# A change to a kernel

A Trainium2 kernel in Tile. Each change is traced through the code before it is run; then its result is given, and at the end why.

## The inputs

From the reference program:

~~~python
kernel_name = 'mk_gnn_preln_d2_gnn_r8_4cfd62'
~~~

The reference program's inputs, by name, type and shape:

~~~text
x: float32 [6250, 128]
src: int32 [200000]
dst: int32 [200000]
edge_attr_64: float32 [200000, 64]
edge_weight: float32 [200000]
L0_gnn_We1: float32 [64, 128]
L0_gnn_be1: float32 [128]
L0_gnn_We2: float32 [128, 128]
L0_gnn_be2: float32 [128]
L0_gnn_Wt: float32 [1, 128]
L0_gnn_bt: float32 [128]
L0_gnn_Wn1: float32 [256, 128]
L0_gnn_bn1: float32 [128]
L0_gnn_Wn2: float32 [128, 128]
L0_gnn_bn2: float32 [128]
L1_gnn_W1: float32 [128, 128]
L1_gnn_b1: float32 [128]
L1_gnn_W2: float32 [128, 128]
L1_gnn_b2: float32 [128]
~~~

## The kernel

This version passes the check below. Parts that the changes do not touch are left out, as marked.

~~~python
import math
from contextlib import ExitStack
import concourse.bass as bass
import concourse.tile as tile
from concourse import mybir
F32 = mybir.dt.float32
F16 = mybir.dt.float16
I32 = mybir.dt.int32
U8 = mybir.dt.uint8
AF = mybir.ActivationFunctionType
OP = mybir.AluOpType
AX = mybir.AxisListType
PSUM = bass.MemoryType.PSUM
DRAM = bass.MemoryType.DRAM
P = 128
GT = 4
LD = 2
EPS = 1e-5
CLAMPED = "clamped to this range on chip"
SE, SW = 192, 384
LC = 200
STEP = 7
MOST = 255
# ... lines 24 to 30 stand in the diff
        0.925, 0.95, 0.98)
CUTS_B = (0.35, 0.6, 0.8, 0.93)
Z = 4.5
def spread_of(m, z=Z):
    return m * (1.0 - 1.0 / (9 * m) + z / (3.0 * math.sqrt(m))) ** 3
class Piece:
    def __init__(self, lo, hi, groups, wmax):
        self.lo, self.hi, self.groups, self.wmax = lo, hi, groups, wmax
        self.next_lo = None
class Plan:
    def __init__(self, n_nodes, n_edges):
        self.n_nodes, self.n_edges = n_nodes, n_edges
        self.ET = ET = (n_edges + P - 1) // P
        r = self.reach
        self.groups = [(t, min(GT, ET - t), r(t, min(GT, ET - t))) for t in range(0, ET, GT)]
        self.NG = len(self.groups)
        self.wmax = max(w for _, _, w in self.groups)
        limit = int(KEEP * ET)
        early = min(EARLY, limit // 3)
        blocks, cur, used, t = [], [], 0, 0
        while True:
            n = 1
            while n < 8 and r(t, n + 1) <= CAP:
                n += 1
            w = r(t, n)
            if used + w > SE:
                left, o = SE - used, 0
                for i, (t0, n0, w0) in enumerate(cur):
                    w1 = w0 + left // len(cur) + (1 if len(cur) - i <= left % len(cur) else 0)
                    cur[i] = (t0, n0, w1, o)
                    o += w1
                blocks.append(cur)
                cur, used = [], 0
                if t >= early:
                    break
            cur.append((t, n, w))
# ... lines 67 to 70 left out
        while t < limit:
            b0, cur = t, []
            while True:
                n = 1
                while n < 8 and r(t, n + 1) <= CAP:
                    n += 1
                w = r(t, n)
                if cur and self.span(b0, t - b0) + 1 + w > SW:
                    break
                cur.append((t, n, w, None))
                t += n
            blocks.append(cur)
        self.TA = t
        self.blocks = blocks
        self.agroups = [(t, n, w) for b in blocks for t, n, w, _ in b]
        self.NA = len(self.agroups)
        self.awmax = max(w for _, _, w in self.agroups)
        self.bgroups = [(t, min(GT, ET - t), r(t, min(GT, ET - t))) for t in range(self.TA, ET, GT)]
        self.NBG = len(self.bgroups)
        top = (n_nodes + P - 1) // P * P
        self.p0 = self.pieces(self.groups, [int(c * self.NG) for c in CUTS])
# ... lines 92 to 99 left out
        self.CA = self.bhi[-1] + SW
# ... lines 101 to 103 left out
        self.o_a = self.NG
# ... lines 105 to 127 left out
    def pieces(self, groups, cuts):
        cuts = sorted({0, len(groups)} | {c for c in cuts if 0 < c < len(groups)})
        out = []
        for c0, c1 in zip(cuts[:-1], cuts[1:]):
# ... lines 132 to 134 left out
            w = max(w for _, _, w in groups[c0:c1])
# ... lines 136 to 145 left out
    def tables(self):
        import numpy as np
        late = np.zeros((1, self.TA), np.float32)
        for t, n, w in self.agroups[self.ND - 1:]:
            late[0, t:t + n - 1] = -1
        lim = np.array([[w - 1 for _, _, w in self.runs[0] + self.runs[1]]], np.float32)
# ... lines 152 to 158 left out
        for i in range(self.NA):
            regs[1, self.o_a + i] = self.bhi[self.NE] if i < self.ND else SW - self.awmax
# ... lines 161 to 170 left out
    def bases(self, dst):
# ... lines 172 to 181 left out
        for o, gs in ((0, self.groups), (self.o_a, self.agroups), (self.o_b, self.bgroups)):
            for i, (t, _, _) in enumerate(gs):
# ... lines 184 to 196 left out
def build(tc, a, out, n_nodes, n_edges):
    nc = tc.nc
    pl = Plan(n_nodes, n_edges)
    NT = (n_nodes + P - 1) // P
    NTF = n_nodes // P
    NREM = n_nodes - NTF * P
    ET, NG, NA, NBG, TA = pl.ET, pl.NG, pl.NA, pl.NBG, pl.TA
# ... lines 204 to 211 left out
    NBL = len(pl.blocks)
    HB = (NT + 1) // 2
    ONE = 512 // NT
    with ExitStack() as ctx:
        consts = ctx.enter_context(tc.tile_pool(name="consts", bufs=1))
        dram = ctx.enter_context(tc.tile_pool(name="dram", bufs=1, space=DRAM))
        gtab = dram.tile([n_nodes, 3 * 64], F32, name="gtab")
        htab = dram.tile([n_nodes, 2 * P], F16, name="htab")
        x1d = dram.tile([n_nodes, P], F32, name="x1d")
        wide = [SE if i < pl.NE else SW for i in range(NBL)]
        cnt = [dram.tile([P, NT * wide[i]], F16 if i < pl.NE else U8, name=f"cnt{i}") for i in range(NBL)]
        part = [dram.tile([P, SW], F32, name=f"part{i}") for i in range(NBL)]
        XB = [0] * NBL
# ... lines 225 to 229 left out
        def row_ap(ap, off, parts, n):
            return bass.AP(tensor=ap.tensor, offset=ap.offset + off, ap=[[0, parts], [1, n]])
# ... lines 232 to 244 left out
        iotah = consts.tile([P, NI], F16, name="iotah")
        iotapf = consts.tile([P, 1], F32, name="iotapf")
        ident = consts.tile([P, P], F32, name="ident")
        identh = consts.tile([P, P], F16, name="identh")
        onesh = consts.tile([P, P], F16, name="onesh")
        dl = consts.tile([P, ET], F16, name="dl")
        dl2 = consts.tile([P, ET], F16, name="dl2")
        key = consts.tile([P, TA], F32, name="key")
        key2 = consts.tile([P, TA], F16, name="key2")
# ... lines 254 to 261 left out
        for t, n, w in pl.agroups:
            width.update((u, w) for u in range(t, t + n))
        def lead(bp):
            cuts = [0] + list(range(NG, NR, 400)) + [NR]
            wid = max(b - a for a, b in zip(cuts[:-1], cuts[1:]))
            for c0, c1 in zip(cuts[:-1], cuts[1:]):
# ... lines 268 to 273 left out
                if c0 == 0:
                    kb = keys(bp, 0)
                    next(kb)
# ... lines 277 to 311 left out
        def keys(bp, c):
            t0, t1 = c * LC, min((c + 1) * LC, ET)
            n, m = t1 - t0, max(0, min(t1, TA) - t0)
# ... lines 315 to 337 left out
            while u < t0 + m:
                w = width[u]
                e = u
                while e < t0 + m and width[e] == w:
# ... lines 342 to 349 left out
            eq = bp.tile([P, LC], F16, name="eq")
# ... lines 351 to 359 left out
        def fits(bp, t0, t1):
            r = 0
            for i, d in enumerate((dl, dl2)):
                for u, n, _ in pl.runs[i]:
# ... lines 364 to 409 left out
        def node_chunks(a0, a1):
            res, s = [], a0
            while s < a1:
# ... lines 413 to 424 left out
        def nodes_in(wp, pp, hv):
# ... lines 426 to 439 left out
            def roots(b, mv):
                k, rows = 4 * (len(b) - 1) + b[-1][1], b[0][2]
                v, w, y, u, nm = (wp.tile([P, 8], F32, name=f"nt{i}")[:rows, :k] for i in range(5))
                for i, (s, _, _) in enumerate(b):
                    rsnm[s] = (y, nm, 4 * i)
                if batches.index(b) % 2 == 0 or b is batches[1]:
# ... lines 446 to 452 left out
                for _ in range(3):
# ... lines 454 to 459 left out
            def moments(b, mv):
# ... lines 461 to 463 left out
                todo = [(4 * i + j, xs[s][:rows, j], rows) for i, (s, k, rows) in enumerate(b) for j in range(k)]
                for i in range(len(todo) + 2):
                    if i < len(todo):
                        o, x, rows = todo[i]
                        yield nc.vector.bn_stats(st[:rows, o], x)
                    if i >= 2:
                        o, x, rows = todo[i - 2]
                        yield nc.vector.bn_aggr(mv[:rows, o], st[:rows, o])
            def norms():
                prev = iter(())
                for b in batches + [None]:
                    if b is not None:
# ... lines 476 to 480 left out
                    while live:
                        for it in list(live):
                            if next(it, it) is it:
                                live.remove(it)
                    yield 1
                    if b is not None:
# ... lines 487 to 501 left out
            def copy(s, k, rows):
                hT[s] = wp.tile([P, 4, P], F32, name="hT")
                nc.scalar.activation(hT[s][:, :k, :rows], pt[s][:, :k, :rows], AF.Copy)
# ... lines 505 to 515 left out
            for g4 in g4s:
                nc.scalar.activation(g4[:, :, P:192], identh.bitcast(F32)[:, None, :].to_broadcast([P, 4, 64]),
                                     AF.Copy)
            yield 1
            nit = norms()
            next(nit)
            next(nit)
            for c in range(nch + 3):
                if c < nch:
                    apply(*chunks[c])
                if c % 2 == 0:
                    next(nit, None)
# ... lines 528 to 542 left out
        def newton(v, y, u, nm, mv):
# ... lines 544 to 546 left out
            for _ in range(3):
# ... lines 548 to 557 left out
        def add_h(x4, s, k, rows, h2):
            h = h2[:, s:s + k].rearrange("p j a c -> p j (a c)").bitcast(F32)
            nc.vector.tensor_add(x4[:rows, :k], x4[:rows, :k], h[:rows])
        def mid_chunk(wp, pp, get, s, k, rows, h2, tag, q, x4=None):
            hl = h2[:, s:s + k]
            if x4 is None:
# ... lines 564 to 568 left out
                add_h(x4, s, k, rows, h2)
# ... lines 570 to 590 left out
            for _ in newton(*(t[:rows, :k] for t in (v, y, u, nm)), mv[:rows, :k]):
# ... lines 592 to 606 left out
        def out_chunk(wp, pp, cols, s, k, rows, h2, xt=None):
            n = (k - 1) * P + rows
            if xt is None:
# ... lines 610 to 614 left out
            for j in range(k):
                for i in range(2):
                    nc.tensor.matmul(pt[:, j, :rows], h2[:rows, s + j, i], identh[:rows, :rows],
# ... lines 618 to 639 left out
        def regs(engine, i, k, top):
            _, vals = nc.values_load_multi_w_load_instructions(
# ... lines 642 to 645 left out
        def edges_main(h2, late):
            with ExitStack() as c2:
# ... lines 648 to 651 left out
                mp = c2.enter_context(tc.tile_pool(name="emid", bufs=2))
                pA = c2.enter_context(tc.tile_pool(name="epA", bufs=1, space=PSUM))
                pK = c2.enter_context(tc.tile_pool(name="epK", bufs=1, space=PSUM))
                c2.enter_context(tc.manual_schedule())
                ld, st, todo = {}, {}, []
                asz = max(p.hi - p.lo for p in pl.p0)
                cur = {}
                clear = []
                def ready_piece(i):
# ... lines 661 to 663 left out
                    cur["next"] = t
                    for part in range(2):
                        for c in range(k, p.hi - p.lo, 256):
                            e = min(c + 256, p.hi - p.lo)
                            clear.append(lambda part=part, c=c, e=e: nc.vector.memset(t[:, part, c:e], 0.0))
                def open_piece(i):
                    while clear:
                        clear.pop(0)()
                    p, t = pl.p0[i], cur["next"]
                    if i:
                        q, old = pl.p0[i - 1], cur["acc"]
                        k = q.hi - p.lo
                        nc.vector.tensor_copy(t[:, :, 0:k], old[:, :, p.lo - q.lo:p.lo - q.lo + k])
                    cur.update(i=i, acc=t)
                def close_piece():
                    p, t = pl.p0[cur["i"]], cur["acc"]
                    get = lambda r, c, n: t[:, r, c - p.lo:c - p.lo + n]
                    chunks = last_chunks() if p is pl.p0[-1] else node_chunks(p.lo // P, p.next_lo // P)
                    for s, k, rows in chunks:
                        todo.append((get, s, k, rows))
                def load(L):
                    c0, c1 = L * LD * GT * P, min((L + 1) * LD * GT * P, EPAD)
                    e = lp.tile([64, LD * GT * P], F32, name="ea")
                    nc.sync.dma_start(e[:, 0:c1 - c0], a["eaT"][:, c0:c1])
                    tb = lp.tile([P, LD * GT * P], F32, name="tb")
                    nc.sync.dma_start(tb[:, 0:c1 - c0], row_ap(a["ew"], c0, P, c1 - c0))
                    ld[L] = (e, tb)
                def fetch(g):
                    t0, k, w = groups[g]
                    G4 = gp.tile([P, GT, 192], F32, name="G4")
# ... lines 694 to 696 left out
                def gate(g):
# ... lines 698 to 700 left out
                    o = (g % LD) * GT * P
                    d["tw"] = wp.tile([P, GT * P], F32, name="tw")
                    nc.scalar.activation(d["tw"][:, :n], tb[:, o:o + n], AF.Sigmoid, bias=bt, scale=wtc)
                def first(g):
# ... lines 705 to 707 left out
                    o = (g % LD) * GT * P
                    d["p1"] = pA.tile([P, GT * P], F32, name="p1", tag="p1")
                    nc.tensor.matmul(d["p1"][:, :n], we1, e[:, o:o + n], start=True, stop=True)
                def relu1(g):
                    d = st[g]
                    n = d["n"]
                    d["r1"] = wp.tile([P, GT * P], F32, name="r1")
                    nc.scalar.activation(d["r1"][:, :n], d["p1"][:, :n], AF.Relu, bias=be1, scale=1.0)
                def second(g):
                    d = st[g]
                    n = d["n"]
                    p = pA.tile([P, GT * P], F32, name="pb2")
                    nc.tensor.matmul(p[:, :n], we2, d["r1"][:, :n], start=True, stop=True)
                    d["ef"] = wp.tile([P, GT * P], F32, name="ef")
# ... lines 722 to 730 left out
                banks = [pK.tile([P, 512], F32, name=f"pk{i}") for i in range(4)]
                turn = {"at": 0}
                LAST = int(UNTIL * NG)
                G3 = min(t for t, _, w in pl.agroups[pl.ND:] + [(TA, 0, NT)] if w > ONE) // GT
                def ring():
                    turn["at"] = (turn["at"] + 1) % (3 if FIRST * NG - 4 < cur["g"] < G3 else 4)
                    return banks[turn["at"]]
# ... lines 738 to 740 left out
                def blk_of(b):
                    r = raws[b % 2]
                    if b < pl.NE:
                        r = r.bitcast(F16)
                    return r.rearrange("p (x w) -> p x w", x=NT)
                def one_hots(g):
                    t0, k, _ = groups[g]
                    k = min(k, TA - t0)
                    if k <= 0:
                        return
                    for t in range(t0, t0 + k):
                        w = tile_of[t][4]
                        n = NT * w
                        R = wp.tile([P, NI], F16, name="R", bufs=8)
# ... lines 755 to 757 left out
                    if tile_of[t0 + k - 1][1] >= pl.ND - 1:
                        C = wp.tile([P, GT, NT], F16, name="C", bufs=3)
# ... lines 760 to 763 left out
                def count(g, j):
                    if not 0 <= g < NG or j >= groups[g][1] or groups[g][0] + j >= TA:
# ... lines 766 to 769 left out
                    obs[t] = st[g]["G4"][:, j, P:192].bitcast(F16)
                    dense = gi >= pl.ND
                    if b != kst["b"]:
                        kst.update(b=b, blk=blk_of(b), i=0)
                    xm = NT if w <= ONE else HB
                    parts = [(0, xm)] + ([(xm, NT)] if xm < NT else [])
                    if t == t0:
                        kst["ps"] = [ring() for _ in parts]
                    ps = kst["ps"]
                    last = t == t0 + n - 1
                    for c, (x0, x1) in enumerate(parts):
                        nc.tensor.matmul(ps[c][:, :(x1 - x0) * w], obs[t], R[:, x0 * w:x1 * w],
                                         start=(t == t0), stop=(last and not (dense and t == t0)))
                        if dense and t == t0:
                            nc.tensor.matmul(
                                ps[c][:, :(x1 - x0) * w].rearrange("p (x w) -> p x w", w=w)[:, :, 0],
                                obs[t - 1], hot[t - 1][1][:, x0:x1], start=False, stop=last)
                    hot.pop(t - 8, None)
                    obs.pop(t - 8, None)
                    if not last:
                        return
                    blk = kst["blk"]
                    if dense:
                        if kst["i"] % 4 == 0:
                            k = min(4, len(pl.blocks[b]) - kst["i"])
                            kst["regs"] = regs(ACT, pl.o_a + gi, k, SW - AW)
# ... lines 796 to 801 left out
                    for (x0, x1), q in zip(parts, ps):
                        nc.scalar.activation(
                            blk[:, x0:x1, at], q[:, :(x1 - x0) * w].rearrange("p (x w) -> p x w", w=w), AF.Copy)
                    if kst["i"] == len(pl.blocks[b]):
                        for c in range(8):
                            stores.append((b, blk, NT * c // 8, NT * (c + 1) // 8))
                stores = []
                def store():
                    if stores:
                        b, blk, x0, x1 = stores.pop(0)
                        nc.sync.dma_start(cnt[b][:, x0 * wide[b]:x1 * wide[b]],
                                          blk[:, x0:x1].rearrange("p x w -> p (x w)"))
                def ready():
                    return min([c[2] for c in active] + [c[1] for c in todo] + [pl.p0[cur["i"]].lo // P])
                def early():
                    for b in range(pl.NE, NBL):
                        while b >= kst["b"] or any(x[0] == b for x in stores):
                            yield 0
                        xe = min(ready(), (LAST - cur["g"] - 4) // EVERY)
                        if xe < 4:
                            return
                        p = banks[3][:, 0:SW]
                        prev = None
                        for x in range(xe + 1):
                            if x < xe:
                                if x % 4 == 0:
                                    n = min(4, xe - x)
                                    u = wp.tile([P, 4, SW], U8, name="eu")
                                    nc.sync.dma_start(u[:, 0:n].rearrange("p x w -> p (x w)"),
                                                      cnt[b][:, x * SW:(x + n) * SW])
                                    if x == 0:
                                        yield 1
                                f = wp.tile([P, SW], F16, name="ef16")
                                if x % 2:
                                    nc.vector.tensor_copy(f, u[:, x % 4])
                                else:
                                    nc.scalar.activation(f, u[:, x % 4], AF.Copy)
                            if prev is not None:
                                for i in range(2):
                                    nc.tensor.matmul(p, h2[:, x - 1, i], prev, start=(x == 1 and i == 0),
                                                     stop=(x == xe and i == 1))
                            prev = f
                            yield 1
                        t = wp.tile([P, SW], F32, name="part")
                        nc.scalar.activation(t, p, AF.Copy)
                        nc.sync.dma_start(part[b], t)
                        XB[b] = xe
                def again():
                    n = MORE * SW
                    slots = []
                    for r in raws[1:]:
                        for o in range(0, NT * SW - 3 * n + 1, 3 * n):
                            slots.append((r[:, o:o + n].rearrange("p (x w) -> p x w", w=SW),
                                          r[:, o + n:o + 3 * n].bitcast(F16).rearrange("p (x w) -> p x w", w=SW)))
                    plan = []
                    def ahead():
# ... lines 858 to 864 stand in the diff
                                yield b, x, min(x + MORE, x1), x1
                    src = ahead()
                    LA, LW = len(slots) - 2, 2
                    k, p = 0, None
                    while True:
                        while len(plan) < k + LA:
                            c = next(src, None)
                            if c is None:
                                break
                            plan.append(c)
                            b, x0, x1, _ = c
                            t, _ = slots[(len(plan) - 1) % len(slots)]
                            nc.sync.dma_start(t[:, 0:x1 - x0].rearrange("p x w -> p (x w)"),
                                              cnt[b][:, x0 * SW:x1 * SW])
                            if len(plan) > LA:
                                break
                        for i in ([k + LW] if k else range(LW + 1)):
                            if i < len(plan):
                                b, x0, x1, _ = plan[i]
                                t, f = slots[i % len(slots)]
                                m = (x1 - x0 + 1) // 2
                                nc.vector.tensor_copy(f[:, 0:m], t[:, 0:m])
                                if x1 - x0 > m:
                                    nc.scalar.activation(f[:, m:x1 - x0], t[:, m:x1 - x0], AF.Copy)
                        if k == len(plan):
                            return
                        b, x0, x1, xe = plan[k]
                        if x0 == 0:
                            p = banks[b % 2][:, 0:SW]
                        f = slots[k % len(slots)][1]
                        for x in range(x0, x1):
                            for i in range(2):
                                nc.tensor.matmul(p, h2[:, x, i], f[:, x - x0], start=(x == 0 and i == 0),
                                                 stop=(x + 1 == xe and i == 1))
                        XB[b] = x1
                        k += 1
                        if x1 == xe:
                            t = wp.tile([P, SW], F32, name="part")
# ... lines 903 to 908 stand in the diff
                    d = st[g]
                    if j0 == 0:
                        d["pz"] = pA.tile([P, GT, P], F32, name="pz")
                    for j in range(j0, min(j0 + 2, d["k"])):
                        nc.tensor.matmul(d["pz"][:, j], d["ef"][:, j * P:(j + 1) * P], wn1b,
                                         start=True, stop=True)
                def pre(g):
                    d = st[g]
                    k = d["k"]
                    d["z"] = wp.tile([P, GT, P], F32, name="z")
                    nc.vector.tensor_add(d["z"][:, :k], d["pz"][:, :k], d["G4"][:, :k, 0:P])
                def act(g):
                    d = st[g]
                    k = d["k"]
                    d["hi"] = wp.tile([P, GT, P], F16, name="hi")
                    nc.scalar.activation(d["hi"][:, :k], d["z"][:, :k], AF.Relu)
                def low(g):
                    d = st[g]
                    k = d["k"]
                    d["lo"] = wp.tile([P, GT, P], F16, name="lo")
                    nc.vector.scalar_tensor_tensor(d["lo"][:, :k], d["z"][:, :k], 0.0, d["hi"][:, :k],
                                                   op0=OP.max, op1=OP.subtract)
                def sel(g):
                    d = st[g]
                    k, w = d["k"], d["w"]
                    d["S"] = wp.tile([P, GT, WMAX], F16, name="S")
                    onehot(d["S"][:, :k, :w], w, dl[:, d["t0"]:d["t0"] + k])
# ... lines 936 to 948 left out
                def put(g):
                    d = st.pop(g)
                    w, p = d["w"], d["ps"]
                    pc = pl.p0[cur["i"]]
                    i = g - pc.groups[0]
                    if i % 4 == 0:
                        cur["regs"] = regs(DVE, g, min(4, pc.groups[1] - g), pc.hi - pc.lo - pc.wmax)
                    v, acc = cur["regs"][i % 4], cur["acc"]
                    nc.vector.tensor_add(acc[:, :, bass.ds(v, w)], acc[:, :, bass.ds(v, w)],
                                         p[:, :, :w])
                    if g + 4 == pc.groups[1] and g + 4 < NG:
                        ready_piece(cur["i"] + 1)
                    if g + 1 == pc.groups[1]:
                        close_piece()
                        if g + 1 < NG:
                            open_piece(cur["i"] + 1)
                def run(f, g):
                    if 0 <= g < NG:
                        f(g)
                active, held = [], {}
                def last_chunks():
                    p = pl.p0[-1]
                    c = node_chunks(p.lo // P, p.next_lo // P)
                    if len(c) > 1 and c[-1][2] < P and c[-2][1] < 4 and p.hi >= NT * P:
                        s, k, _ = c[-2]
                        c[-2:] = [(s, k + 1, P)]
                    return c
                def hold():
                    s, k, rows = last_chunks()[-1]
                    t = mp.tile([P, k, P], F32, name="xl", bufs=1)
                    m = k if rows < P else min(k, NTF - s)
                    if m:
                        nc.sync.dma_start(t[:rows, :m], rows_of(a["x"], s, m, rows))
                    if m < k:
                        nc.vector.memset(t[:, m:k], 0.0)
                        nc.sync.dma_start(t[:NREM, m:k], rows_of(a["x"], NTF, 1, NREM))
                    held[s] = (t, s, m, rows), (t[:, m:k], s + m, k - m, NREM)
                def tick(kinds, most=1):
                    if clear and "v" in kinds:
                        clear.pop(0)()
                        return True
                    while len(active) < most and todo:
                        c = todo.pop(0)
                        it = mid_chunk(mp, pA, *c, h2, "ps", nc.sync, held[c[1]][0][0] if c[1] in held else None)
                        active.append([it, next(it), c[1], (c[2] + 1) // 2])
                    for c in active:
                        if c[1] in kinds:
                            c[3] -= c[1] == "p"
                            c[1] = next(c[0], None)
                            if c[1] is None:
# ... lines 999 to 1011 stand in the diff
                    run(fetch, g)
                    tick("d", most)
                    run(act, g - 3)
                    run(first, g)
                    count(g - 3, 0)
                    run(one_hots, g - 2)
                    tick("v", most)
                    run(gate, g)
                    tick("a", most)
                    count(g - 3, 1)
                    run(relu1, g)
                    run(sel, g - 3)
                    tick("v", most)
                    run(low, g - 3)
                    tick("v", most)
                    run(put, g - 4)
                    tick("v", most)
                    run(second, g - 1)
                    tick("v", most)
                    tick("p", most)
                    tick("a", most)
# ... lines 1033 to 1039 stand in the diff
                    mix(g - 2, 2)
                    count(g - 3, 3)
                    tick("v", most)
                    run(pre, g - 2)
                    tick("v", most)
                    run(seg, g - 3)
                    if g == NG - 12:
                        for i in range(FIRSTS):
                            nc.sync.dma_start(places[i], cnt[0][:, i * STEP * SE:(i + 1) * STEP * SE].bitcast(U8))
                    if g == NG - 6:
                        hold()
                    if g == NG - 2:
# ... lines 1052 to 1059 stand in the diff
                    store()
                for _ in late:
                    pass
                n = 0
                while todo or active or clear:
                    if not active:
                        tick("dvap", 4)
                    for _ in range(len(active)):
                        c = active[0]
# ... lines 1069 to 1077 stand in the diff
                GB = 9
                LA, LW = len(places), 4
                fp = c2.enter_context(tc.tile_pool(name="afull", bufs=LW + 2))
                gp = c2.enter_context(tc.tile_pool(name="agath", bufs=GB))
                wp = c2.enter_context(tc.tile_pool(name="awork", bufs=2))
                cp = c2.enter_context(tc.tile_pool(name="aacc", bufs=1))
                pK = c2.enter_context(tc.tile_pool(name="apK", bufs=2, space=PSUM))
                pD = c2.enter_context(tc.tile_pool(name="apD", bufs=2, space=PSUM))
                pO = c2.enter_context(tc.tile_pool(name="apO", bufs=3, space=PSUM))
                c2.enter_context(tc.manual_schedule())
                todo, active = [], []
                acca = cp.tile([P, pl.CA + SW], F32, name="acca")
                accb = [cp.tile([P, p.hi - p.lo], F32, name=f"accb{i}") for i, p in enumerate(pl.pb)]
                zeros = cp.tile([P, SW], F32, name="zeros")
                s = pl.pb[0].lo // P
                xt = (s, cp.tile([P, NT - s, P], F32, name="xt"))
                cur = {"b": 0}
                done = set()
                def keep_rows():
                    s = xt[0]
                    nc.sync.dma_start(xt[1][:, 0:NTF - s], rows_of(x1d, s, NTF - s, P))
                    if NREM:
                        nc.sync.dma_start(xt[1][:NREM, NTF - s:], rows_of(x1d, NTF, 1, NREM))
                def emit(p, t, lo, hi):
                    for s, k, rows in node_chunks(lo // P, hi // P):
                        n = (k - 1) * P + rows
                        todo.append((t[:, s * P - p:s * P - p + n], s, k, rows))
                def join():
                    if len(done) < 2 or "j" in done:
                        return
                    done.add("j")
                    p = pl.pb[0]
                    k = pl.CA - p.lo
                    nc.vector.tensor_add(accb[0][:, 0:k], accb[0][:, 0:k], acca[:, p.lo:pl.CA])
                    emit(p.lo, accb[0], p.lo, p.next_lo)
                def finish_b():
                    i = cur["b"]
                    p = pl.pb[i]
                    if i + 1 < len(pl.pb):
                        q = pl.pb[i + 1]
                        k = p.hi - q.lo
                        nc.vector.tensor_add(accb[i + 1][:, 0:k], accb[i + 1][:, 0:k],
                                             accb[i][:, q.lo - p.lo:q.lo - p.lo + k])
                    cur["b"] += 1
                    if i == 0:
                        done.add("b")
                        join()
                    else:
                        emit(p.lo, accb[i], p.lo, p.next_lo)
                steps = [(b, x0, min(x0 + STEP, NT)) for b in range(NBL) for x0 in range(XB[b], NT, STEP)]
                counts, bytes8, parts = {}, {}, {}
                def load(i):
                    if i >= len(steps):
# ... lines 1131 to 1146 stand in the diff
                    t, n = bytes8.pop(i), steps[i][2] - steps[i][1]
                    f = counts[i] = fp.tile([P, STEP, SW], F16, name="cf")
                    m = (4 * n + 3) // 7
                    nc.vector.tensor_copy(f[:, 0:m], t[:, 0:m])
                    if m < n:
                        nc.scalar.activation(f[:, m:n], t[:, m:n], AF.Copy)
                gb = {}
                def pool_load(g):
                    t0, k, w = pl.bgroups[g]
                    H4 = gp.tile([P, GT, 2, P], F16, name="H4")
                    for j in range(k):
                        gather(H4[:, j].rearrange("p a c -> p (a c)"), htab, srcT[:, t0 + j:t0 + j + 1])
                    gb[g] = H4
                def pool_mm(g):
                    t0, k, w = pl.bgroups[g]
                    H4 = gb.pop(g)
                    S = wp.tile([P, GT, WMAX], F16, name="S2")
                    onehot(S[:, :k, :w], w, dl2[:, t0:t0 + k])
                    p = pD.tile([P, WMAX], F32, name="pa")
                    for j in range(k):
                        for i in range(2):
                            nc.tensor.matmul(p[:, :w], H4[:, j, i], S[:, j, :w],
                                             start=(j == 0 and i == 0), stop=(j == k - 1 and i == 1))
                    gb[g] = p
                def pool_put(g):
                    w, p = pl.bgroups[g][2], gb.pop(g)
                    pc, t = pl.pb[cur["b"]], accb[cur["b"]]
                    i = g - pc.groups[0]
                    if i % 4 == 0:
                        cur["regs"] = regs(DVE, pl.o_b + g, min(4, pc.groups[1] - g), pc.hi - pc.lo - pc.wmax)
                    v = cur["regs"][i % 4]
                    nc.vector.tensor_add(t[:, bass.ds(v, w)], t[:, bass.ds(v, w)], p[:, :w])
                    if g + 1 == pc.groups[1]:
                        finish_b()
                def block_put(b, p):
# ... lines 1182 to 1187 stand in the diff
                                nc.vector.tensor_add(acca[:, bass.ds(v, w)], acca[:, bass.ds(v, w)],
                                                     p[:, o:o + w])
                    else:
                        lo, hi = pl.blo[b], pl.bhi[b]
                        (v,) = regs(DVE, pl.o_k + b, 1, hi - lo)
                        to = acca[:, lo:hi + SW][:, bass.ds(v, SW)]
                        if XB[b]:
                            nc.vector.tensor_add(to, p, parts.pop(b))
                        else:
                            nc.vector.tensor_copy(to, p)
                        if b + 1 == NBL:
                            w = pl.agroups[-1][2]
                            (v,) = regs(DVE, pl.o_z, 1, pl.CA - w - lo)
                            nc.vector.tensor_copy(acca[:, lo + w:][:, bass.ds(v, SW)], zeros)
                    if b + 1 < NBL:
                        nxt = pl.blo[b + 1] if b + 1 >= pl.NE else 0
                        emit(0, acca, cur.get("end", 0), nxt)
                        cur["end"] = max(cur.get("end", 0), nxt)
                    else:
                        emit(0, acca, cur.get("end", 0), pl.pb[0].lo)
                        done.add("a")
                        join()
                def side(most=1):
                    while len(active) < most and todo:
                        c = todo.pop(0)
                        active.append(out_chunk(wp, pO, *c, h2, xt if c[1] >= xt[0] else None))
                    spent = 0.0
                    for it in list(active):
                        t = next(it, None)
                        if t is None:
                            active.remove(it)
# ... lines 1219 to 1223 left out
                for i in range(LA):
                    load(i)
                sp = verdict(cp, pO)
                while pg < min(NBG, GB):
                    pool_load(pg)
                    pg += 1
                for i in range(LW):
                    widen(i)
                prev, p = None, None
                for i, (b, x0, x1) in enumerate(steps):
                    if x0 == XB[b]:
                        prev, p = p, pK.tile([P, 512], F32, name="pc")
                        load_part(b + 1)
                    t = counts.pop(i)
                    w = wide[b]
                    for x in range(x0, x1):
                        rows = P if x < NTF else NREM
                        for j in range(2):
                            nc.tensor.matmul(p[:, 0:w], h2[:rows, x, j], t[:rows, x - x0, :],
                                             start=(x == XB[b] and j == 0), stop=(x == NT - 1 and j == 1))
                    now += 2 * (x1 - x0) * w / 2400.0
                    while pt < mm:
                        pool_put(pt)
                        pt += 1
                        if pg < NBG:
                            pool_load(pg)
                            pg += 1
                    if mm < NBG and TG * (mm + 1) + LAG < now:
                        pool_mm(mm)
                        mm += 1
                        now += 0.25
                    widen(i + LW)
                    load(i + LA)
                    if i == 2:
                        for t in (accb[0], acca[:, 0:pl.bhi[pl.NE] + AW], acca[:, pl.blo[-1]:], zeros, *accb[1:]):
                            nc.vector.memset(t, 0.0)
                    if x0 == XB[b] and prev is not None:
                        block_put(b - 1, prev[:, 0:SW])
                    else:
                        now += side()
                        next(sp, None)
                    if i == 4 * LA:
                        keep_rows()
                prev = p
                while pt < NBG or todo or active or prev is not None:
                    late = now > TG * NBG + LAG
                    while pt < mm:
                        pool_put(pt)
                        pt += 1
                        if pg < NBG:
                            pool_load(pg)
                            pg += 1
                    if mm < NBG and (late or TG * (mm + 1) + LAG < now or not (todo or active)):
                        pool_mm(mm)
                        mm += 1
                        now = max(now + 0.25, TG * mm + LAG)
                    if prev is not None:
                        block_put(NBL - 1, prev[:, 0:SW])
                        prev = None
                    if not late or mm == NBG:
                        now += side(3)
                for _ in sp:
                    pass
        def spread(acc, wp, pp, t, hi, lo, deg):
# ... lines 1288 to 1294 left out
            for c in range(NC):
                s = wp.tile([P, 512], F16, name="fs", bufs=2)
# ... lines 1297 to 1307 left out
        def edges_general(acc):
            with tc.tile_pool(name="fw", bufs=1) as wp, \
                    tc.tile_pool(name="fpp", bufs=1, space=PSUM) as pp:
                nc.vector.memset(acc, 0.0)
                with tc.For_i(0, ET, 1) as t:
# ... lines 1313 to 1336 left out
                    hi = wp.tile([P, P], F16, name="fhi")
                    nc.scalar.activation(hi, z, AF.Relu)
                    lo = wp.tile([P, P], F16, name="flo")
                    nc.vector.scalar_tensor_tensor(lo, z, 0.0, hi, op0=OP.max, op1=OP.subtract)
                    spread(acc, wp, pp, t, hi, lo, True)
        def agg_general(acc):
            with tc.tile_pool(name="gw", bufs=1) as wp, \
                    tc.tile_pool(name="gpp", bufs=1, space=PSUM) as pp:
                nc.vector.memset(acc[:, 0], 0.0)
                with tc.For_i(0, ET, 1) as t:
                    ix = wp.tile([P, 1], I32, name="ix2")
                    nc.sync.dma_start(ix, a["srcT"][:, bass.ds(t, 1)])
                    H = wp.tile([P, 2, P], F16, name="fH")
                    gather(H.rearrange("p a c -> p (a c)"), htab, ix)
                    spread(acc, wp, pp, t, H[:, 0], H[:, 1], False)
        hp = ctx.enter_context(tc.tile_pool(name="h2p", bufs=1))
        assert 2 * SE == SW
        raws = [hp.tile([P, NT * SW], U8, name=f"blk{i}") for i in range(2)]
        places = [r[:, o:o + STEP * SW] for r in raws for o in range(0, NT * SW - STEP * SW + 1, STEP * SW)]
        FIRSTS = min(len(places) // 2, NT // STEP)
        h2 = hp.tile([P, NT, 2, P], F16, name="h2")
        hv = h2.rearrange("p t a c -> p t (a c)").bitcast(F32)
# ... lines 1359 to 1364 left out
        with ExitStack() as c2:
# ... lines 1366 to 1379 left out
            next(n1)
# ... lines 1381 to 1386 left out
            next(n1)
# ... lines 1388 to 1392 left out
            got = next(late)
            for _ in n1:
                pass
            while got != 2:
                got = next(late)
        edges_main(h2, late)
        lc.close()
        agg_main(h2)
        flag = nc.values_load(flagi[0:1, 0:1], min_val=0, max_val=1)
        with tc.If(flag != 0):
            with tc.tile_pool(name="facc", bufs=1) as fa:
                acc = fa.tile([P, 2, NC * 512], F32, name="facc")
                h2 = fa.tile([P, NT, 2, P], F16, name="fh2")
                for s, k, rows in node_chunks(0, NT):
                    with tc.tile_pool(name="n0", bufs=1) as wp:
# ... lines 1408 to 1412 left out
                        for _ in newton(*(t[:rows, :k] for t in (v, rs, u, nm)), mv[:rows, :k]):
                            pass
                        normal(h2[:, s:s + k].rearrange("p j a c -> p j (a c)").bitcast(F32),
                               x4, k, rs, nm, 0, rows)
                edges_general(acc)
                with tc.tile_pool(name="n2", bufs=2) as wp, \
                        tc.tile_pool(name="n2p", bufs=2, space=PSUM) as pp:
                    for c in node_chunks(0, NT):
                        for _ in mid_chunk(wp, pp, lambda r, c, n: acc[:, r, c:c + n], *c, h2, "pn", nc.sync):
                            pass
                agg_general(acc)
                with tc.tile_pool(name="n3", bufs=2) as wp, \
                        tc.tile_pool(name="n3p", bufs=2, space=PSUM) as pp:
                    for s, k, rows in node_chunks(0, NT):
                        n = (k - 1) * P + rows
                        for _ in out_chunk(wp, pp, acc[:, 0, s * P:s * P + n], s, k, rows, h2):
                            pass
N_NODES, N_EDGES = 6250, 200000
def kernel(x, src, dst, edge_attr_64, edge_weight, L0_gnn_We1, L0_gnn_be1, L0_gnn_We2, L0_gnn_be2,
# ... lines 1432 to 1437 left out
    ins.update(We1=L0_gnn_We1, be1=L0_gnn_be1, We2=L0_gnn_We2, be2=L0_gnn_be2, Wt=L0_gnn_Wt,
# ... lines 1439 to 1471 left out
~~~

## The check

Each version is built for the chip and then run in the instruction-level simulator with its race detector on. The run must end, and the outputs must be finite and agree with the reference within bounds. A version can fail by a data race, a semaphore race, a deadlock, NaN or inf, wrong values, a read of memory that it has not written, or a refusal by the build. The simulator fills memory that was never written with NaN and refuses most reads of bytes that still belong to an earlier tile. Tile gives a tile its slot at its first write; tiles of one tag take their slots in the order in which the code first writes them, while other ready work may be reordered; a deadlock over slots is found when the kernel is built.

## Change 1, to the kernel above

~~~diff
--- before.py
+++ after.py
@@ -24,7 +24,7 @@
 KEEP = 0.85
 CAP = 10
 MORE = 2
-STOP = 8
+STOP = 14
 FIRST, UNTIL, EVERY = 0.35, 0.55, 1
 EARLY = 300
 CUTS = (0.2, 0.3, 0.38, 0.45, 0.5, 0.55, 0.59, 0.63, 0.67, 0.71, 0.745, 0.78, 0.81, 0.84, 0.87, 0.9,
@@ -858,7 +858,7 @@
                         for b in range(pl.NE, NBL):
                             if XB[b]:
                                 continue
-                            if cur["last"]:
+                            if cur["g"] >= NG - STOP:
                                 return
                             x1 = min(ready(), NTF)
                             for x in range(0, x1, MORE):
@@ -903,6 +903,29 @@
                             nc.scalar.activation(t, p, AF.Copy)
                             nc.sync.dma_start(part[b], t)
                         yield x1 == xe
+                def head_block():
+                    if FIRSTS < 2:
+                        return
+                    xe = min((FIRSTS - 1) * STEP, ready())
+                    xe -= xe % STEP
+                    p = banks[2][:, 0:SE]
+                    for x in range(xe):
+                        f = places[x // STEP].bitcast(F16).rearrange("p (x w) -> p x w", w=SE)
+                        for i in range(2):
+                            nc.tensor.matmul(p, h2[:, x, i], f[:, x % STEP], start=(x == 0 and i == 0),
+                                             stop=(x + 1 == xe and i == 1))
+                        if x % 3 == 2:
+                            yield 1
+                    if xe:
+                        t = wp.tile([P, SW], F32, name="part")
+                        nc.scalar.activation(t[:, 0:SE], p, AF.Copy)
+                        nc.sync.dma_start(part[0][:, 0:SE], t[:, 0:SE])
+                    XB[0] = xe
+                def fill():
+                    for it in (more, first_block):
+                        if it is not None and next(it, None) is not None:
+                            return True
+                    return False
                 def mix(g, j0):
                     if not 0 <= g < NG:
                         return
@@ -999,13 +1022,13 @@
                                 active.remove(c)
                             return True
                     return False
-                more, soon = None, early()
-                cur.update(g=0, last=False)
+                more, soon, first_block = None, early(), head_block()
+                cur["g"] = 0
                 ready_piece(0)
                 open_piece(0)
                 load(0)
                 for g in range(NG + 5):
-                    cur.update(end=g >= NG, last=g >= NG + 2, g=g)
+                    cur.update(end=g >= NG, g=g)
                     most = 1 if groups[min(g, NG - 1)][0] < TA else 2
                     if g % LD == 0 and (g // LD + 1) * LD < NG:
                         load(g // LD + 1)
@@ -1033,7 +1056,7 @@
                     count(g - 3, 2)
                     if FIRST * NG < g < G3 and g % EVERY == 0:
                         next(soon, 0)
-                    if (g - 4) * GT > TA and not stores and g < NG - STOP:
+                    if (g - 4) * GT > TA and not stores and g < NG:
                         more = more or again()
                         next(more, None)
                     mix(g - 2, 0)
@@ -1052,8 +1075,8 @@
                         for c in sum(held.values(), ()):
                             if c[2]:
                                 add_h(*c, h2)
-                    if g >= NG and more:
-                        next(more, None)
+                    if g >= NG:
+                        fill()
                     next(late, None)
                     store()
                 while stores:
@@ -1069,9 +1092,8 @@
                         if tick("dvap", 4) and c in active:
                             active.append(active.pop(0))
                     n += 1
-                    if n % 3 == 0 and more and not todo:
-                        next(more, None)
-                for _ in more or ():
+                    fill()
+                while fill():
                     pass
         def agg_main(h2):
             with ExitStack() as c2:
@@ -1131,16 +1153,16 @@
                         return
                     b, x0, x1 = steps[i]
                     w = wide[b]
-                    t = places[i % LA]
+                    t = places[(i + XB[0] // STEP) % LA]
                     if b < pl.NE:
                         t = t.bitcast(F16)
                     (counts if b < pl.NE else bytes8)[i] = t.rearrange("p (x w) -> p x w", w=w)
-                    if i >= FIRSTS:
+                    if i + XB[0] // STEP >= FIRSTS:
                         nc.sync.dma_start(t[:, 0:(x1 - x0) * w], cnt[b][:, x0 * w:x1 * w])
                 def load_part(b):
                     if b < NBL and XB[b]:
                         parts[b] = cp.tile([P, SW], F32, name="cp", bufs=3)
-                        nc.sync.dma_start(parts[b], part[b])
+                        nc.sync.dma_start(parts[b][:, 0:wide[b]], part[b][:, 0:wide[b]])
                 def widen(i):
                     if i not in bytes8:
                         return
@@ -1182,6 +1204,10 @@
                     if b < pl.NE:
                         g0 = pl.o_a + sum(len(x) for x in pl.blocks[:b])
                         gs = pl.blocks[b]
+                        if XB[b]:
+                            t = parts.pop(b)[:, 0:SE]
+                            nc.vector.tensor_add(t, t, p[:, 0:SE])
+                            p = t
                         for q in range(0, len(gs), 4):
                             sub = gs[q:q + 4]
                             for (t0, n, w, o), v in zip(sub, regs(DVE, g0 + q, len(sub), pl.bhi[pl.NE])):
~~~

### Trace

1. The hunks, in order.
 - `STOP` goes from 8 to 14.
 - `ahead()` stops opening blocks at `cur["g"] >= NG - STOP`.
 - New `head_block()` multiplies `h2` with the counts of block 0 out of `places[0..]` into `banks[2]`, stores `part[0][:, 0:SE]` and sets `XB[0]`. New `fill()` advances `more`, then `first_block`.
 - `cur["last"]` goes and `first_block` is created.
 - `more` is now advanced up to `g < NG`, not only up to `g < NG - STOP`; the conditions on `TA` and `stores` stay.
 - `fill()` replaces `next(more)` at the tail, in the `while` loop and in the closing drain.
 - `load(i)` shifts its place index by `XB[0] // STEP`.
 - `load_part` moves only `wide[b]` columns.
 - `block_put` for `b < pl.NE` adds `parts.pop(b)` to `p` when `XB[b]` is non-zero.

2. Sizes. N_NODES is 6250, so NT = 49, NTF = 48, NREM = 106. A raw has 49*384 = 18816 bytes per partition and a place has 7*384 = 2688, which gives 7 places per raw and 14 in all; LA = 14. `FIRSTS = min(14 // 2, 49 // 7)` = 7. ET = 1563 and NG = 391.

3. Does `head_block` read bytes that hold block 0? At `g == NG - 12` the code issues `nc.sync.dma_start(places[i], cnt[0][...].bitcast(U8))` for i = 0..6. Each source is 7*192 F16 values, 2688 bytes. `head_block` runs only from `fill()`, at g >= NG, so these writes come earlier in the program and Tile orders the reads behind them. `again()` takes its slots from `raws[1:]`, while places 0..6 are the seven of `raws[0]`. No overwrite.

4. Is `banks[2]` free? `again()` uses `banks[b % 2]`, that is 0 and 1; `early()` uses 3. `count` returns for tiles past TA, about 0.85*1563 = 1328, so its last group is near 332. The new accumulation opens with `start` at x = 0, i = 0 and closes at x + 1 == xe, i = 1. One group is open in that bank, and it covers 192 of 512 columns. The `activation` evacuation follows in program order. This is sound.

5. Does `fill()` drain everything? `again()` yields `x1 == xe`, a bool and never None. `head_block` yields 1 after x = 2, 5, ..., 41, and its next call runs the tail and ends. `while fill(): pass` therefore leaves only after `XB[0] = xe` has been executed. `more` has its turn first, so `xe` is evaluated late.

6. What is `xe`? `min((7 - 1) * 7, ready())` is at most 42. `ready()` is the lowest s in `active` and `todo`, bounded by the lo of the current piece. From g >= NG the current piece is the last one, beginning near 0.98*49, block 47 or so. The piece before it covers 0.95 to 0.98. Pieces closed by group 0.9*391 = 352 have had over 35 iterations with several ticks each. `ready()` is thus expected at 44 or more, `xe` = 42, and 42 % 7 = 0. `XB[0]` becomes 42.

7. The load ring with `XB[0] = 42`. `steps` begins with (0, 42, 49). i = 0 gives `places[6]`; 0 + 6 < 7, so no DMA, and place 6 holds x = 42..48 of block 0, as wanted. i = 1 gives `places[7]` and loads. i = 13 gives `places[19 % 14]` = `places[5]`, whose `head_block` readers come earlier, so Tile makes the DMA wait. `load(i + LA)` comes after the matmuls of step i and returns to the same place. The ring is consistent.

8. Who writes `parts[0]`? The loop calls only `load_part(b + 1)`, which gives 1 and up. A call for 0 does not stand in the printed lines; lines 1219 to 1223 before the loop are left out, so this cannot be decided there. The added operands are legal: `tensor_add(t, t, p)` takes one PSUM input and one SBUF input and writes SBUF in fp32, within the Trainium skill's page on PSUM, which allows at most one PSUM tensor input.

9. When does `block_put(0)` run relative to the zeroing of `acca`? The zeroing is `if i == 2: for t in (accb[0], acca[:, 0:pl.bhi[pl.NE] + AW], ...): nc.vector.memset(t, 0.0)`. With `XB[0] = 0`, block 0 took steps i = 0..6 and `block_put(0)` came at i = 7. Trips now:
 - i = 0: x0 = 42 == XB[0], so prev = None and p is new. No put.
 - i = 1: the first step of block 1, x0 == XB[1], so prev is the PSUM tile of block 0. `i == 2` is false. The condition `x0 == XB[b] and prev is not None` holds, and `block_put(0, prev[:, 0:SW])` runs.
 - i = 2: the memset is issued.

10. What does that put read? For b < NE it reaches `nc.vector.tensor_add(acca[:, bass.ds(v, w)], acca[:, bass.ds(v, w)], p[:, o:o + w])`, which reads `acca`. `acca` is a new tile of `cp`, opened in `agg_main`; no printed line writes it before i = 2. The pool's SBUF lies where the pools of `edges_main` were, so the bytes are unwritten or an earlier tile's. Afterwards the memset at i = 2 wipes columns 0 to bhi[NE] + AW, so block 0's contribution would be lost as well. Could `xe` = 35 close this? Then block 0 has steps i = 0 and 1 and the put comes at i = 2, after the memset. That needs `ready()` below 42, which step 6 makes unlikely.

11. Remaining: `block_put` then sets `p = t`, so `acca` is added to SBUF columns o:o + w within 192, all loaded by `0:wide[b]`. Later blocks with XB > 0 are handled as earlier.

12. Weighing: the early put at i = 1 follows from printed lines once `XB[0]` is 42, on every schedule. The missing `parts[0]` load rests on lines not printed and ranks below. The forecast is a read of `acca` before its first write.

Verdict before the run: it reads memory that it has not written, or goes out of bounds (chance of passing: 8 in 100).

### Result

The version read memory that it had not written, or went out of bounds.

~~~text
RuntimeError: Attempt to read data for sbuf tensor acca_32396 (id: 5521) accessed memory that's potentially conflicting with
  - R_28664 (line 754, 
~~~

## Trying a fix

Step 10 found this fault: `acca_32396` is read by the add in `block_put(0)` while its bytes still belong to an `R` tile, `R_28664` (message cut after line 754). The zeroing must precede the put at i = 1; trip 0 is the nearest such place.

~~~diff
--- before.py
+++ after.py
@@ -1281,5 +1281,5 @@
                     widen(i + LW)
                     load(i + LA)
-                    if i == 2:
+                    if i == 0:
                         for t in (accb[0], acca[:, 0:pl.bhi[pl.NE] + AW], acca[:, pl.blo[-1]:], zeros, *accb[1:]):
                             nc.vector.memset(t, 0.0)
~~~

The memsets now stand before every `block_put` and `pool_put`, so the adds read zeros and no later memset wipes block 0. Their new waits are only on earlier users of the space. `parts.pop(0)` precedes the failing add in the code and raised nothing, so a left-out line likely calls `load_part(0)`. Remaining risk: a fault the early stop hid, such as a wrong partial sum or a left-out use of these tiles. Chance of passing: 86 in 100.

The patched version passed the check.

The run confirms the cause and that `parts[0]` is filled; the forecast's `load_part(0)` was a guess at left-out lines. The patched version was not run on a chip. It cures the fault and gives up no part of the change, only the later place of the memsets. "trip 0 is the nearest such place" is false: in trip 1 the memset lines also stand ahead of `block_put`, so `if i == 1:` would also put them before this put (not run).

## Why change 1 failed

The deciding rule is the checker's: it refuses most reads of bytes that still belong to an earlier tile, the add in `block_put(0)` among them. Before the change, the seven steps of block 0 put its sum at i = 7, well after the memset in trip 2.

A chip would be harmed (not run): by the code, the put adds onto stale bytes, and the memset in trip 2 then wipes block 0's sums in the zeroed columns.

The trace in hindsight. Steps 9 and 10 decided it, and they hold.

One wording is false. Step 12 speaks of "The missing `parts[0]` load", which step 8 had left open. `parts` starts empty, and the build got past `parts.pop(b)` for b = 0, so lines left out fill that entry; the patched version adds no load and passes.

Step 6 estimated `ready()` at 44 or more partly by guess. The failure settles what matters: a put ahead of the memset needs a single remaining step, hence `xe` = 42, not 35. Step 10's placement of the pool over that of `edges_main` is confirmed by `R` in the message.

To carry over. When a change shortens the first block of a loop by doing part of it earlier, recompute the trip at which that block's accumulation is issued, and compare it with any initialisation tied to a fixed trip number.
